# A change to a kernel

A Trainium2 kernel in raw Bass. Each change is traced through the code before it is run; then its result is given, and at the end why.

## The inputs

From the reference program:

~~~python
kernel_name = 'mk_flamingo_gated_d1_seqx_r4_d77ec5'
~~~

The reference program's inputs, by name, type and shape:

~~~text
x: float32 [4, 512, 512]
itok_BxS_13_99985: int32 [4, 512]
ctx_2048: float32 [4, 512, 512]
g_xattn: float32 [1]
g_ffn: float32 [1]
L0_ffn_w_gate: float32 [2048, 512]
L0_ffn_w_up: float32 [2048, 512]
L0_ffn_w_down: float32 [512, 2048]
~~~

## The kernel

This version passes the check below. Parts that the changes do not touch are left out, as marked.

~~~python
from contextlib import ExitStack
import concourse.bass as bass
from concourse import mybir
F32 = mybir.dt.float32
F32R = mybir.dt.float32r
BF16 = mybir.dt.bfloat16
I32 = mybir.dt.int32
ALU = mybir.AluOpType
ACT = mybir.ActivationFunctionType
AX_X = mybir.AxisListType.X
P = 128
T = 2048
D = 512
F = 2048
E = 4
NT = T // P
DC = D // P
FC = F // P
NQ = F // 512
VOCAB = 25000
PER_EXPERT = VOCAB // E
NI = NT + E - 1
N_LEAD = NT - 3
LN_EPS = 1e-5
Q_EPS = 1e-5
QB = 128.0
MAGIC = 12582912.0
HAD_SCALE = float(F) ** -0.5
C_ID, C_H, C_TRI, C_ONE, C_IOTA = 0, P, 2 * P, 3 * P, 4 * P
C_TOK, C_ROW = 5 * P, 5 * P + NT
C_PART, C_N = 5 * P + 2 * NT, 5 * P + 2 * NT + 4
def ds(i, n=1):
    return bass.ds(i, n)
class Steps:
    def __init__(self, eng, sem, base=0):
        self.eng, self.sem, self.base, self.n = eng, sem, base, 0
    def did(self, ins):
        ins.then_inc(self.sem, 1)
        self.n += 1
        return self.n
    def wait(self, number=None):
        self.eng.wait_ge(self.sem, self.base + (self.n if number is None else number))
def gated_moe_bitnet_kernel(nc, x, ids, ctxt, wgate, wup, wdown, gates, consts, out):
    with ExitStack() as persistent:
        def sb(name, shape, dt, stack=persistent):
            return stack.enter_context(nc.sbuf_tensor(name, shape, dt))
        def sem(name):
            return persistent.enter_context(nc.semaphore(name))
# ... lines 49 to 91 left out
        xn = scratch[:, 0:2, :]
        sil = scratch[:, 2, :]
        act = scratch[:, 3, :]
        xT_hi = sb("xT_hi", [P, D], F32R, early)
        xT_lo = sb("xT_lo", [P, D], F32R, early)
        aT_hi = sb("aT_hi", [P, D], F32R, early)
        aT_lo = sb("aT_lo", [P, D], F32R, early)
        idt = sb("idt", [P, NT], I32, early)
        member = sb("member", [P, E, NT], F32, early)
        total = sb("total", [P, E * NT], F32, early)
        incl = sb("incl", [P, E * NT], F32, early)
        excl = sb("excl", [P, E * NT], F32, early)
        place = sb("place", [P, E, NT], F32, early)
        pos = sb("pos", [P, NT], F32, early)
        pos_i = sb("pos_i", [P, NT], I32, early)
        hi_i = sb("hi_i", [P, NT], I32, early)
        lo_i = sb("lo_i", [P, NT], I32, early)
        hi_f = sb("hi_f", [P, NT], F32, early)
        lo_f = sb("lo_f", [P, NT], BF16, early)
        iota_bf = sb("iota_bf", [P, P], BF16, early)
        pick_part = sb("pick_part", [P, NT, 2, NT], BF16, early)
        order_part = sb("order_part", [P, 2, NT], F32, early)
        start = sb("start", [P, E + 1], F32, early)
        start_i = sb("start_i", [P, E], I32, early)
        cut_i = sb("cut_i", [P, E], I32, early)
        cut = sb("cut", [P, E], F32, early)
        cut_row = sb("cut_row", [P, E], F32, early)
        cut_place = sb("cut_place", [P, E], F32, early)
        tile_e = sb("tile_e", [P, NT], F32, early)
        place_e = sb("place_e", [P, NT], F32, early)
        base_mask = sb("base_mask", [P, NT], F32, early)
        cut_mask = sb("cut_mask", [P, 3, 4], F32, early)
        weight = sb("weight", [P, NI], F32, early)
        tile_tab = sb("tile_tab", [P, NI], I32, early)
        exp_tab = sb("exp_tab", [P, NI], I32, early)
        early.close()
        late = ExitStack()
        xqT = sb("xqT", [P, 2, DC, P], BF16, late)
        sg = sb("sg", [P, 2, 512], F32, late)
        prod = sb("prod", [P, 2, FC, P], F32, late)
        bfly = sb("bfly", [P, FC, P], F32, late)
        mixed = sb("mixed", [P, 2, FC, P], F32, late)
        mT = sb("mT", [P, 2, 4, P], F32, late)
        y = sb("y", [P, 2, F], F32, late)
        yq = sb("yq", [P, 2, F], BF16, late)
        yqT = sb("yqT", [P, 2, 4, P], BF16, late)
        ymax_part = sb("ymax_part", [P, 2, 3], F32, late)
        ymax = sb("ymax", [P, 2], F32, late)
        yamax = sb("yamax", [P, 2], F32, late)
        yrec = sb("yrec", [P, 2], F32, late)
        yqs = sb("yqs", [P, 2], F32, late)
        yqs_minus = sb("yqs_minus", [P, 2], F32, late)
        out_s = sb("out_s", [P, NT], F32, late)
        res = sb("res", [P, 2, D], F32, late)
        late.close()
        bank = [persistent.enter_context(nc.psum_tensor(f"bank{b}", [P, 512], F32)) for b in range(8)]
        ps_xT, ps_h, ps_aT, ps_y, ps_rank, ps_order, ps_wsum = (bank[b] for b in (0, 1, 2, 3, 4, 5, 6))
        ps_y_last = bank[4]
        ps_gate, ps_up, ps_mT, ps_had, ps_yT, ps_down, ps_xqT = bank[0], (bank[1], bank[2]), *bank[3:8]
        yT_bf, xqT_bf = (b_[:, 0:D // 2].bitcast(BF16).rearrange("p (b m) -> p b m", m=P) for b_ in (ps_yT, ps_xqT))
        end_mT, end_had, end_yT, end_down = (ps_mT, ps_gate), (ps_had, ps_up[0]), (yT_bf, xqT_bf), (ps_down, ps_up[1])
        in_ids, in_small = sem("in_ids"), sem("in_small")
        in_slot = [sem(f"in_slot{c}") for c in range(4)]
        gathered = [sem(f"gathered{t}") for t in range(7)]
        dve_step, pool_step, act_step = sem("dve_step"), sem("pool_step"), sem("act_step")
        member_set, rank_done, picks_set, order_done, order_set = map(
            sem, ("member_set", "rank_done", "picks_set", "order_done", "order_set"))
        tables_set, tanh_done, id_bf_set = sem("tables_set"), sem("tanh_done"), sem("id_bf_set")
        ct_hi_set, ct_lo_set = sem("ct_hi_set"), sem("ct_lo_set")
        stats_set, rstd_set, xn_set = sem("stats_set"), sem("rstd_set"), sem("xn_set")
        xT_done, xT_hi_set, xT_lo_set = sem("xT_done"), sem("xT_hi_set"), sem("xT_lo_set")
        h_done, sil_set, act_set = sem("h_done"), sem("sil_set"), sem("act_set")
        aT_done, aT_hi_set, aT_lo_set = sem("aT_done"), sem("aT_hi_set"), sem("aT_lo_set")
        y_done, item_done = sem("y_done"), sem("item_done")
        wabs_set, wsum_done = sem("wabs_set"), sem("wsum_done")
        wclip_set, wq_set = sem("wclip_set"), sem("wq_set")
        fstats_set, frstd_set, xq_set = sem("fstats_set"), sem("frstd_set"), sem("xq_set")
        xamax_set, factors_set, xn2_set, xqs_set, xround_set = map(
            sem, ("xamax_set", "factors_set", "xn2_set", "xqs_set", "xround_set"))
        factor_c_set = sem("factor_c_set")
        pick_tile_set, row_picks_set = sem("pick_tile_set"), sem("row_picks_set")
        top_set, xrec_set, yamax_set, yrec_set = map(sem, ("top_set", "xrec_set", "yamax_set", "yrec_set"))
        xqT_done, xqT_set = sem("xqT_done"), sem("xqT_set")
        gate_done, up_done, sg_set, prod_set = sem("gate_done"), sem("up_done"), sem("sg_set"), sem("prod_set")
        mixed_set, mT_done, mT_set = sem("mixed_set"), sem("mT_done"), sem("mT_set")
        had_done, y_set = sem("had_done"), sem("y_set")
        yqs_set, yround_set, yq_set, yq_end_set = map(
            sem, ("yqs_set", "yround_set", "yq_set", "yq_end_set"))
        yT_done, yqT_set, down_done, res_set = sem("yT_done"), sem("yqT_set"), sem("down_done"), sem("res_set")
        stored = [sem("stored0"), sem("stored1")]
        res_free = sem("res_free")
        block = persistent.enter_context(nc.Block())
        W_DRAM = (wgate, wup, wdown)
        @block.sync
        def _(sp):
            sp.dma_start(idt[:, :], ids).then_inc(in_ids, 16)
            sp.dma_start(cst[:, :], consts).then_inc(in_small, 16)
            sp.dma_start(gate_in[:, :], gates).then_inc(in_small, 16)
            for e in range(E):
                sp.dma_start(stage[:, e, :], ctxt[:, e, :]).then_inc(in_slot[e], 16)
            for w in range(3):
                for c in range(4):
                    if w == 0:
                        sp.wait_ge(ct_lo_set, c + 1)
                    else:
                        sp.wait_ge(wq_set, 4 * (w - 1) + c + 1)
                    sp.dma_start(stage[:, c, :], W_DRAM[w][:, c, :]).then_inc(in_slot[c], 16)
        @block.gpsimd
        def _(pool):
            nc.gpsimd.memset(neg_half[:, :], -0.5).then_inc(pool_step, 1)
            nc.gpsimd.nop().then_inc(res_free, 1)
            nc.gpsimd.nop().then_inc(res_free, 1)
            pool.wait_ge(order_set, 1)
            n = 1
            def gather(t):
                pool.indirect_dma_start(out=xs[:, t, :], out_offset=None, in_=x,
                                        in_offset=bass.IndirectOffsetOnAxis(ap=order[:, t:t + 1], axis=0),
                                        bounds_check=T - 1).then_inc(gathered[min(t, 6)], 16)
            def item_scale(k, n):
                b = k % 2
                pool.wait_ge(stats_set, k + 1)
                nc.gpsimd.tensor_scalar(item_var[:, b:b + 1], item_mv[:, b, 1:2], 1.0, LN_EPS, ALU.mult,
                                        ALU.add).then_inc(pool_step, 1)
                pool.wait_ge(pool_step, n + 1)
                nc.gpsimd.tensor_tensor(item_rstd[:, b:b + 1], item_var[:, b:b + 1], neg_half[:, :],
                                        ALU.pow).then_inc(rstd_set, 1)
                return n + 1
            for t in range(4):
                gather(t)
            n = item_scale(0, n)
            gather(4)
# ... lines 223 to 228 left out
            for k in range(3, NI):
                n = item_scale(k, n)
            def ffn_scale(t, n):
                b = t % 2
                pool.wait_ge(fstats_set, t + 1)
                nc.gpsimd.tensor_scalar(ffn_var[:, b:b + 1], ffn_mv[:, b, 1:2], 1.0, LN_EPS, ALU.mult,
                                        ALU.add).then_inc(pool_step, 1)
                pool.wait_ge(pool_step, n + 1)
                nc.gpsimd.tensor_tensor(ffn_rstd[:, b:b + 1], ffn_var[:, b:b + 1], neg_half[:, :],
                                        ALU.pow).then_inc(pool_step, 1)
                pool.wait_ge(pool_step, n + 2)
                nc.gpsimd.tensor_scalar(ffn_shift[:, b:b + 1], ffn_mv[:, b, 0:1], ffn_rstd[:, b:b + 1], -1.0,
                                        ALU.mult, ALU.mult).then_inc(frstd_set, 1)
                return n + 2
            def x_int_scale(t):
                b = t % 2
                pool.wait_ge(xrec_set, t + 1)
                nc.gpsimd.tensor_scalar(xqs[:, b:b + 1], xrec[:, b:b + 1], QB, 1.0, ALU.mult,
                                        ALU.mult).then_inc(xqs_set, 1)
            def y_int_scale(t):
                b = t % 2
                pool.wait_ge(yamax_set, t + 1)
                nc.gpsimd.tensor_scalar(out_s[:, t:t + 1], yamax[:, b:b + 1], down_c[:, :], 1.0, ALU.mult, ALU.mult)
                pool.wait_ge(yrec_set, t + 1)
                nc.gpsimd.tensor_scalar(yqs[:, b:b + 1], yrec[:, b:b + 1], up_s[:, t:t + 1], QB, ALU.mult,
                                        ALU.mult).then_inc(yqs_set, 1)
            def ffn_factors(t):
                b = t % 2
                pool.wait_ge(xamax_set, t + 1)
                if t >= 2:
                    pool.wait_ge(sg_set, NQ * (t - 1))
                nc.gpsimd.tensor_scalar(gate_s[:, b:b + 1], xamax[:, b:b + 1], gate_c[:, :], 1.0, ALU.mult, ALU.mult)
                nc.gpsimd.tensor_scalar(up_s[:, t:t + 1], xamax[:, b:b + 1], up_c[:, :], 1.0, ALU.mult,
                                        ALU.mult).then_inc(factors_set, 1)
            n = ffn_scale(0, n)
            n = ffn_scale(1, n)
            x_int_scale(0)
            pool.wait_ge(factor_c_set, 1)
            ffn_factors(0)
            for t in range(NT + 4):
                if 3 <= t <= NT:
                    y_int_scale(t - 3)
                if t + 1 < NT:
                    ffn_factors(t + 1)
                    x_int_scale(t + 1)
                if t >= 4:
                    r = t - 4
                    pool.wait_ge(res_set, r + 1)
                    pool.indirect_dma_start(out=out, in_=res[:, r % 2, :], in_offset=None,
                                            out_offset=bass.IndirectOffsetOnAxis(ap=order[:, r:r + 1], axis=0),
                                            bounds_check=T - 1).then_inc(stored[r % 2], 16)
                    if r >= 1:
                        pool.wait_ge(stored[(r - 1) % 2], 16 * ((r - 1) // 2 + 1))
                        pool.nop().then_inc(res_free, 1)
                if t + 2 < NT:
                    n = ffn_scale(t + 2, n)
            pool.wait_ge(stored[0], 16 * (NT // 2))
            pool.wait_ge(stored[1], 16 * (NT // 2))
        @block.tensor
        def _(pe):
            def f32_transposes(bank_, src, done):
                for c in range(4):
                    last = nc.tensor.transpose(bank_[:, c * P:(c + 1) * P], src(c), ident)
                last.then_inc(done, 1)
            pe.wait_ge(in_small, 32)
            pe.wait_ge(member_set, 1)
            m = member[:, :, :].rearrange("p e t -> p (e t)")
            nc.tensor.matmul(ps_rank[:, 0:64], cst[:, C_TRI:C_TRI + P], m, start=True, stop=True)
            nc.tensor.matmul(ps_order[:, 64:128], cst[:, C_ONE:C_ONE + P], m, start=True,
                             stop=True).then_inc(rank_done, 1)
            pe.wait_ge(picks_set, 1)
            pe.wait_ge(row_picks_set, 1)
            for t in range(NT):
                last = nc.tensor.matmul(ps_wsum[:, 0:2 * NT], pick_row[:, t, :],
                                        pick_part[:, t, :, :].rearrange("p a t -> p (a t)"),
                                        start=(t == 0), stop=(t == NT - 1))
            last.then_inc(order_done, 1)
            def expert_of(k):
                return pe.value_load(exp_tab[0:1, ds(k)], min_val=0, max_val=E - 1)
            def product(bank_, lhs_hi, lhs_lo, e, done):
                last = None
                for c in range(DC):
                    cols = slice(c * P, (c + 1) * P)
                    for n, (l, r) in enumerate(((lhs_hi, ct_hi), (lhs_hi, ct_lo), (lhs_lo, ct_hi))):
                        last = nc.tensor.matmul(bank_[:, :], l[:, cols], r[:, ds(e * DC + c), :],
                                                start=(c == 0 and n == 0), stop=(c == DC - 1 and n == 2))
                last.then_inc(done, 1)
            def x_transposes(k, b):
                pe.wait_ge(xn_set, k + 1)
                f32_transposes(ps_xT, lambda c: xn[:, b, c * P:(c + 1) * P], xT_done)
            def up_product(k, b, first=False):
                e = expert_of(k)
                pe.wait_ge(ct_hi_set, e + 1)
                pe.wait_ge(ct_lo_set, e + 1)
                pe.wait_ge(xT_hi_set, k + 1)
                pe.wait_ge(xT_lo_set, k + 1)
                if not first:
                    pe.wait_ge(act_set, k)
                product(ps_h, xT_hi[:, :], xT_lo[:, :], e, h_done)
            def a_transposes(k):
                pe.wait_ge(act_set, k + 1)
                f32_transposes(ps_aT, lambda c: act[:, c * P:(c + 1) * P], aT_done)
            def down_product(k, bank_=ps_y):
                e = expert_of(k)
                pe.wait_ge(aT_hi_set, k + 1)
                pe.wait_ge(aT_lo_set, k + 1)
                product(bank_, aT_hi[:, :], aT_lo[:, :], e, y_done)
# ... lines 336 to 340 left out
            def round_(w, last=False):
                for i in range(6):
                    k = w * 6 + (i + 1)
                    up_product(k, (i + 1) % 2)
                    if i == 2:
                        pe.wait_ge(wabs_set, w * 4 + 4)
                        nc.tensor.matmul(ps_wsum[:, 0:4], cst[:, C_ONE:C_ONE + P],
                                         wabs[:, :], start=True, stop=True).then_inc(wsum_done, 1)
                    if not (last and i == 5):
                        x_transposes(k + 1, i % 2)
                    down_product(k - 1)
                    a_transposes(k)
            with pe.Fori(0, 2) as w:
                round_(w)
            round_(2, last=True)
            def x_int_transposes(t, b):
                pe.wait_ge(xq_set, t + 1)
                for c in range(DC):
                    last = nc.tensor.transpose(xqT_bf[:, c, :], xq[:, b, c * P:(c + 1) * P], ident_bf[:, :])
                last.then_inc(xqT_done, 1)
            def gate_up(t, b, n):
                if n == 0:
                    pe.wait_ge(xqT_set, t + 1)
                q = t * NQ + n
                if not (isinstance(q, int) and q == 0):
                    pe.wait_ge(sg_set, q)
                for c in range(DC):
                    last = nc.tensor.matmul(ps_gate[:, :], xqT[:, b, c, :],
                                            wq[:, 0, c * F + 512 * n:c * F + 512 * (n + 1)],
                                            start=(c == 0), stop=(c == DC - 1))
                last.then_inc(gate_done, 1)
                if not (isinstance(q, int) and q < 2):
                    pe.wait_ge(prod_set, q - 1)
                for c in range(DC):
                    last = nc.tensor.matmul(ps_up[n % 2][:, :], xqT[:, b, c, :],
                                            wq[:, 1, c * F + 512 * n:c * F + 512 * (n + 1)],
                                            start=(c == 0), stop=(c == DC - 1))
                last.then_inc(up_done, 1)
            def mix_transposes(t, b, n, bank_):
                if n % 2 == 0:
                    pe.wait_ge(mixed_set, t * 2 + (n // 2 + 1))
                f32_transposes(bank_, lambda c: mixed[:, b, 4 * n + c, :], mT_done)
            def hadamard(t, n, bank_):
                pe.wait_ge(mT_set, t * NQ + n + 1)
                for c in range(4):
                    last = nc.tensor.matmul(bank_[:, c * P:(c + 1) * P], mT[:, n % 2, c, :], had, start=True, stop=True)
                last.then_inc(had_done, 1)
            def y_transposes(t, b, m, bank_, end=False):
                if end:
                    pe.wait_ge(yq_end_set, (t - (NT - 2)) * NQ + (m + 1))
                else:
                    pe.wait_ge(yq_set, t * NQ + (m + 1))
                for g in range(4):
                    block_ = m * 4 + g
                    last = nc.tensor.transpose(bank_[:, g, :], yq[:, b, block_ * P:(block_ + 1) * P], ident_bf[:, :])
                last.then_inc(yT_done, 1)
            def down_product_int(t, m, bank_):
                pe.wait_ge(yqT_set, t * NQ + (m + 1))
                for g in range(4):
                    block_ = m * 4 + g
                    last = nc.tensor.matmul(bank_[:, :], yqT[:, m % 2, g, :], wq[:, 2, block_ * D:(block_ + 1) * D],
                                            start=(m == 0 and g == 0), stop=(m == 3 and g == 3))
                last.then_inc(down_done, 1)
            def body(t, b, gu=True, had_=True, down=True, down_last=True, xt=True):
                for n in range(NQ):
                    y_quarter, t_down, b_down = (down, t - 3, 1 - b) if n >= 2 else (down_last, t - 4, b)
                    m = (n - 2) % NQ
                    if had_:
                        mix_transposes(t - 2, b, n, ps_mT)
                    if y_quarter:
                        y_transposes(t_down, b_down, m, yT_bf)
                    if gu:
                        if isinstance(t, int) and t == 0 and n == 1:
                            pe.wait_ge(aT_lo_set, NI)
                        gate_up(t, b, n)
                    if xt and n == 3:
                        x_int_transposes(t + 1, 1 - b)
                    if had_:
                        q = (t - 2) * NQ + n
                        if not (isinstance(q, int) and q == 0):
# ... lines 421 to 426 left out
            def tail():
                A, B, C = NT - 3, NT - 2, NT - 1
# ... lines 429 to 464 left out
            for t in range(NT - 2, NT + 1):
                body(t, t % 2, gu=t < NT, xt=t < NT - 1)
            tail()
        @block.scalar
        def _(act_e):
# ... lines 470 to 480 left out
            def x_upper(k, b):
                act_e.wait_ge(xT_done, k + 1)
                nc.scalar.activation(xT_hi[:, :], ps_xT[:, :], ACT.Copy).then_inc(xT_hi_set, 1)
            def silu_h(k):
                act_e.wait_ge(h_done, k + 1)
                nc.scalar.activation(sil, ps_h[:, :], ACT.Silu).then_inc(sil_set, 1)
            def a_upper(k):
                act_e.wait_ge(aT_done, k + 1)
                nc.scalar.activation(aT_hi[:, :], ps_aT[:, :], ACT.Copy).then_inc(aT_hi_set, 1)
            def weight_abs(w, c):
                act_e.wait_ge(in_slot[c], w * 16 + 32)
                nc.scalar.activation(wq[:, 2, c * F:(c + 1) * F], stage[:, c, :], ACT.Abs,
                                     accum_out=wabs[:, c:c + 1]).then_inc(wabs_set, 1)
            def weight_round(w, c):
                act_e.wait_ge(wclip_set, w * 4 + (c + 1))
                act_e.wait_ge(ct_hi_set, E)
                nc.scalar.activation(wq[:, ds(w), c * F:(c + 1) * F].rearrange("p a n -> p (a n)"),
                                     stage[:, c, :], ACT.Copy, bias=-MAGIC).then_inc(wq_set, 1)
# ... lines 499 to 502 left out
            def ln_normalise(t, b):
                act_e.wait_ge(frstd_set, t + 1)
                act_e.wait_ge(ct_hi_set, E)
                nc.scalar.activation(xn2[:, b, :], xs[:, ds(t), :].rearrange("p a n -> p (a n)"), ACT.Identity,
                                     scale=ffn_rstd[:, b:b + 1], bias=ffn_shift[:, b:b + 1]).then_inc(xn2_set, 1)
            def ln_round(t, b):
                act_e.wait_ge(xqs_set, t + 1)
                nc.scalar.activation(xn2[:, b, :], xn2[:, b, :], ACT.Copy, bias=MAGIC,
                                     scale=xqs[:, b:b + 1]).then_inc(xround_set, 1)
            def x_int_evacuate(t, b):
                act_e.wait_ge(xqT_done, t + 1)
                nc.scalar.activation(xqT[:, b, :, :], xqT_bf[:, :, :], ACT.Copy).then_inc(xqT_set, 1)
# ... lines 515 to 537 left out
            def y_round(b, m):
                quarter = y[:, b, 512 * m:512 * (m + 1)]
                nc.scalar.activation(quarter, quarter, ACT.Copy, bias=MAGIC,
                                     scale=yqs[:, b:b + 1]).then_inc(yround_set, 1)
            def mT_evacuate(t, n, bank_):
                q = t * NQ + n
                act_e.wait_ge(mT_done, q + 1)
                if not (isinstance(q, int) and q < 2):
                    act_e.wait_ge(had_done, q - 1)
                nc.scalar.activation(mT[:, n % 2, :, :].rearrange("p c m -> p (c m)"), bank_[:, :],
                                     ACT.Copy).then_inc(mT_set, 1)
            def yqT_evacuate(t, m, bank_):
                q = t * NQ + m
                act_e.wait_ge(yT_done, q + 1)
                if not (isinstance(q, int) and q < 2):
                    act_e.wait_ge(down_done, q - 1)
                nc.scalar.activation(yqT[:, m % 2, :, :], bank_[:, :, :], ACT.Copy, scale=-1.0,
                                     bias=QB - 1).then_inc(yqT_set, 1)
            def y_evacuate(t, b, n, bank_):
                act_e.wait_ge(had_done, t * NQ + n + 1)
                nc.scalar.activation(y[:, b, 512 * n:512 * (n + 1)], bank_[:, :], ACT.Copy).then_inc(y_set, 1)
            def y_cut(t, b, m):
                act_e.wait_ge(yround_set, t * NQ + m + 1)
                nc.scalar.activation(yq[:, b, 512 * m:512 * (m + 1)], y[:, b, 512 * m:512 * (m + 1)], ACT.Relu,
                                     scale=-1.0, bias=relu_top[:, :]).then_inc(yq_set, 1)
            def body(t, b, gu=True, had_=True, rnd=True, rnd_last=True, down=True, down_last=True, xt=True):
                for n in range(NQ):
                    rounding, t_rnd, b_rnd = (rnd, t - 3, 1 - b) if n >= 1 else (rnd_last, t - 4, b)
                    m = (n - 1) % NQ
                    if had_:
                        mT_evacuate(t - 2, n, ps_mT)
                    if down if n >= 2 else down_last:
                        yqT_evacuate(t - 3 if n >= 2 else t - 4, (n - 2) % NQ, yT_bf)
                    if rounding and n != 1:
                        y_round(b_rnd, m)
                    if gu:
                        q = t * NQ + n
                        act_e.wait_ge(gate_done, q + 1)
                        if not (isinstance(q, int) and q < 2):
                            act_e.wait_ge(prod_set, q - 1)
                        if n == 0:
                            act_e.wait_ge(factors_set, t + 1)
                        nc.scalar.activation(sg[:, n % 2, :], ps_gate[:, :], ACT.Silu,
                                             scale=gate_s[:, b:b + 1]).then_inc(sg_set, 1)
                    if rounding and n == 1:
# ... lines 583 to 594 left out
            def tail():
                A, B, C = NT - 3, NT - 2, NT - 1
# ... lines 597 to 608 left out
                for t in (B, C):
                    for m in range(1 if t == B else 0, NQ):
                        yqT_evacuate(t, m, end_yT[m % 2])
            act_e.wait_ge(top_set, 1)
# ... lines 613 to 618 left out
            for t in range(NT - 2, NT + 1):
                body(t, t % 2, gu=t < NT, xt=t < NT - 1)
            tail()
        @block.vector
        def _(dve):
            tt, ts, stt = nc.vector.tensor_tensor, nc.vector.tensor_scalar, nc.vector.scalar_tensor_tensor
            st = Steps(dve, dve_step)
            nc.vector.memset(relu_top[:, :], MAGIC + QB - 1).then_inc(top_set, 1)
# ... lines 627 to 630 left out
            st.wait()
            st.did(ts(member[:, 0, :], member[:, 1, :], -1.0, 1.0, ALU.mult, ALU.add))
            for e in range(1, E - 1):
                last = tt(member[:, e, :], member[:, e, :], member[:, e + 1, :], ALU.subtract)
            last.then_inc(member_set, 1)
            def ct_lower(e):
                dve.wait_ge(ct_hi_set, e + 1)
                hi = ct_hi[:, e * DC:(e + 1) * DC, :].rearrange("p c n -> p (c n)")
                lo = ct_lo[:, e * DC:(e + 1) * DC, :].rearrange("p c n -> p (c n)")
                tt(lo, stage[:, e, :], hi.bitcast(F32), ALU.subtract).then_inc(ct_lo_set, 1)
            dve.wait_ge(in_small, 32)
            nc.vector.tensor_copy(ident_bf[:, :], ident).then_inc(id_bf_set, 1)
# ... lines 643 to 645 left out
            st.wait()
            st.did(nc.vector.tensor_tensor_scan(excl[:, :], incl[:, :], total[:, :], 0.0, ALU.mult, ALU.add))
            st.wait()
            st.did(tt(excl[:, :], excl[:, :], total[:, :], ALU.subtract))
            st.wait()
            pl = place[:, :, :].rearrange("p e t -> p (e t)")
            st.did(tt(pl, ps_rank[:, 0:64], excl[:, :], ALU.add))
            st.wait()
            st.did(tt(pl, pl, member[:, :, :].rearrange("p e t -> p (e t)"), ALU.mult))
            st.wait()
            st.did(nc.vector.tensor_reduce(pos[:, :], place[:, :, :].rearrange("p e t -> p t e"), AX_X, ALU.add))
            st.wait()
            st.did(nc.vector.tensor_copy(pos_i[:, :], pos[:, :]))
# ... lines 659 to 664 left out
            st.wait()
            tt(pick_tile[:, :, :], cst[:, C_IOTA:C_IOTA + NT].unsqueeze(1).to_broadcast([P, NT, NT]),
               hi_f[:, :].unsqueeze(2).to_broadcast([P, NT, NT]), ALU.is_equal).then_inc(pick_tile_set, 1)
            st.did(tt(pick_row, iota_bf[:, :].unsqueeze(1).to_broadcast([P, NT, P]),
                      lo_f[:, :].unsqueeze(2).to_broadcast([P, NT, P]), ALU.is_equal))
            dve.wait_ge(pick_tile_set, 1)
            tt(pick_part[:, :, 0, :], pick_tile[:, :, :],
               cst[:, C_IOTA:C_IOTA + NT].unsqueeze(2).to_broadcast([P, NT, NT]), ALU.mult).then_inc(picks_set, 1)
            dve.wait_ge(order_done, 1)
            st.did(nc.vector.tensor_copy(order_part[:, :, :].rearrange("p a t -> p (a t)"), ps_wsum[:, 0:2 * NT]))
            st.wait()
            stt(order[:, :], order_part[:, 0, :], float(P), order_part[:, 1, :], ALU.mult,
                ALU.add).then_inc(order_set, 1)
            ct_lower(0)
            row0 = cst[:, C_ROW:C_ROW + NT]
# ... lines 680 to 689 left out
            for e in range(2, E):
                st.wait()
                st.did(stt(tile_e[:, :], row0, start[:, e:e + 1], tile_e[:, :], ALU.is_ge, ALU.add))
                st.did(stt(place_e[:, :], places, start[:, e:e + 1], place_e[:, :], ALU.is_ge, ALU.add))
            st.wait()
            st.did(tt(base_mask[:, :], place_e[:, :], tile_e[:, :], ALU.is_equal))
            st.did(ts(cut[:, :], cut_i[:, :], float(NT - 1), None, ALU.min))
            st.wait()
            st.did(ts(cut_row[:, :], cut[:, :], float(P), None, ALU.mult))
            st.wait()
            st.did(ts(cut_place[:, :], cut_row[:, :], part, None, ALU.add))
            st.wait()
            st.did(tt(cut_mask[:, :, 0], cut_place[:, 1:E], start[:, 1:E], ALU.is_ge))
            st.did(tt(cut_mask[:, :, 1], cut_place[:, 1:E], start[:, 2:E + 1], ALU.is_lt))
            st.did(tt(cut_mask[:, :, 2], cut_row[:, 1:E], start[:, 1:E], ALU.not_equal))
            st.wait()
            st.did(tt(cut_mask[:, :, 3], cut_mask[:, :, 0], cut_mask[:, :, 1], ALU.mult))
            st.wait()
            st.did(tt(cut_mask[:, :, 3], cut_mask[:, :, 3], cut_mask[:, :, 2], ALU.mult))
            st.wait()
            dve.wait_ge(tanh_done, 1)
            g = tanh_g[:, 0:1]
            L, X = N_LEAD, N_LEAD + E - 1
# ... lines 713 to 723 left out
            def tile_of(k):
                if isinstance(k, int) and k < N_LEAD:
                    return k
                return dve.value_load(tile_tab[0:1, ds(k)], min_val=0, max_val=NT - 1)
            def rows(tau):
                return xs[:, ds(tau), :].rearrange("p a n -> p (a n)")
            def stats(k, b, s, tau=None):
                tau = tile_of(k) if tau is None else tau
                s.did(nc.vector.bn_stats(item_stats[:, b, :], rows(tau)))
                s.wait()
                nc.vector.memset(spacer[:, :], 0.0)
                nc.vector.bn_aggr(item_mv[:, b, :], item_stats[:, b, :]).then_inc(stats_set, 1)
            def normalise(k, b, tau=None):
                tau = tile_of(k) if tau is None else tau
                dve.wait_ge(rstd_set, k + 1)
                dve.wait_ge(stats_set, k + 1)
                ts(xn[:, b, :], rows(tau), item_mv[:, b, 0:1], item_rstd[:, b:b + 1], ALU.subtract,
                   ALU.mult).then_inc(xn_set, 1)
            def x_lower(k, b):
                dve.wait_ge(xT_hi_set, k + 1)
                tt(xT_lo[:, :], ps_xT[:, :], xT_hi[:, :].bitcast(F32), ALU.subtract).then_inc(xT_lo_set, 1)
            def act_mul(k):
                dve.wait_ge(sil_set, k + 1)
                tt(act, ps_h[:, :], sil, ALU.mult).then_inc(act_set, 1)
            def a_lower(k):
                dve.wait_ge(aT_hi_set, k + 1)
                tt(aT_lo[:, :], ps_aT[:, :], aT_hi[:, :].bitcast(F32), ALU.subtract).then_inc(aT_lo_set, 1)
            def update(k, bank_=ps_y, tau=None):
                tau = tile_of(k) if tau is None else tau
                dve.wait_ge(y_done, k + 1)
                stt(rows(tau), bank_[:, :], weight[:, ds(k)], rows(tau), ALU.mult, ALU.add).then_inc(item_done, 1)
            dve.wait_ge(gathered[0], 16)
            stats(0, 0, st)
# ... lines 757 to 770 left out
            def ln_stats(t, b, s):
                s.did(nc.vector.bn_stats(ffn_stats[:, b, :], rows(t)))
            def ln_aggregate(t, b, s):
                s.wait()
                nc.vector.memset(spacer[:, :], 0.0)
                nc.vector.bn_aggr(ffn_mv[:, b, :], ffn_stats[:, b, :]).then_inc(fstats_set, 1)
            def ln_max(t, b, s):
                dve.wait_ge(xn2_set, t + 1)
                return s.did(nc.vector.tensor_reduce(xmax[:, b:b + 1], xn2[:, b, :], AX_X, ALU.max,
                                                     apply_absolute_value=True))
            def ln_clip(b, s, max_step):
                s.wait(max_step)
                ts(xamax[:, b:b + 1], xmax[:, b:b + 1], Q_EPS, None, ALU.max).then_inc(xamax_set, 1)
            def ln_reciprocal(t, b):
                dve.wait_ge(xamax_set, t + 1)
                nc.vector.reciprocal(xrec[:, b:b + 1], xamax[:, b:b + 1]).then_inc(xrec_set, 1)
            def ln_quantise(t, b):
                dve.wait_ge(xround_set, t + 1)
                ts(xq[:, b, :], xn2[:, b, :], MAGIC, QB - 1, ALU.subtract, ALU.min).then_inc(xq_set, 1)
            def round_(w, s, last=False):
                for i in range(6):
# ... lines 792 to 797 left out
                    def clip_above(c):
                        return s.did(ts(stage[:, c, :], stage[:, c, :], wscale[:, ds(w)], 1.0, ALU.mult, ALU.min))
                    if i >= 3:
                        clip_step = clip_above(c)
                    act_mul(k)
                    if last and i == 5:
                        ln_quantise(0, 0)
                    else:
                        x_lower(k + 1, 1 - b)
                    if i == 2:
                        dve.wait_ge(wsum_done, w + 1)
                        s.did(nc.vector.tensor_reduce(wsum[:, ds(w)], ps_wsum[:, 0:4], AX_X, ALU.add))
                        s.wait()
                        s.did(ts(wmean[:, ds(w)], wsum[:, ds(w)], 1.0 / (D * F), Q_EPS, ALU.mult, ALU.max))
# ... lines 812 to 827 left out
                    if i >= 2:
                        s.wait(clip_step)
                        ts(stage[:, c, :], stage[:, c, :], -1.0, MAGIC, ALU.max, ALU.add).then_inc(wclip_set, 1)
                    if not (last and i >= 4):
                        normalise(k + 2, b, tau_next)
                    if last and i == 5:
                        a_lower(k)
                    update(k - 1, tau=tau_update)
                    if not (last and i == 5):
                        a_lower(k)
                    if last and i == 4:
                        step = ln_max(0, 0, s)
                        ln_clip(0, s, step)
                        ln_reciprocal(0, 0)
                    if last and i == 3:
                        s.did(ts(gate_c[:, :], wmean[:, 0:1], 1.0 / QB, None, ALU.mult))
                        s.did(ts(up_c[:, :], wmean[:, 1:2], HAD_SCALE / QB, None, ALU.mult))
                        ts(down_c[:, :], wmean[:, 2:3], tanh_g[:, 1:2], 1.0 / QB, ALU.mult,
                           ALU.mult).then_inc(factor_c_set, 1)
                dve.wait_ge(item_done, w * 6 + 6)
            base, per = st.n, 6 + 3 + 4
            with dve.Fori(0, 2) as w:
                s = Steps(dve, dve_step, w * per + base)
                round_(w, s)
                assert s.n == per
            st.n += 2 * per
            round_(2, st, last=True)
            dve.wait_ge(wq_set, 12)
            def y_max(t, b, part, quarters, s):
                first, end = quarters
                dve.wait_ge(y_set, t * NQ + end)
                return s.did(nc.vector.tensor_reduce(ymax_part[:, b, part:part + 1], y[:, b, 512 * first:512 * end],
                                                     AX_X, ALU.max, apply_absolute_value=True))
            def y_max_all(b, s, part_step, parts=2):
                s.wait(part_step)
                return s.did(nc.vector.tensor_reduce(ymax[:, b:b + 1], ymax_part[:, b, 0:parts], AX_X, ALU.max))
            def y_clip(t, b, s, max_step):
                dve.wait_ge(factors_set, t + 1)
                s.wait(max_step)
                ts(yamax[:, b:b + 1], ymax[:, b:b + 1], up_s[:, ds(t)], Q_EPS, ALU.mult, ALU.max).then_inc(yamax_set, 1)
            def y_reciprocal(t, b):
                dve.wait_ge(yamax_set, t + 1)
                nc.vector.reciprocal(yrec[:, b:b + 1], yamax[:, b:b + 1]).then_inc(yrec_set, 1)
            def multiply(t, b, n):
                dve.wait_ge(sg_set, t * NQ + (n + 1))
                dve.wait_ge(up_done, t * NQ + (n + 1))
                tt(prod[:, b, 4 * n:4 * n + 4, :].rearrange("p c m -> p (c m)"), ps_up[n % 2][:, :],
                   sg[:, n % 2, :], ALU.mult).then_inc(prod_set, 1)
            def butterfly(b, n, half):
                src = (prod[:, b, :, :], bfly[:, :, :], prod[:, b, :, :], bfly[:, :, :])[n]
                dst = (bfly[:, :, :], prod[:, b, :, :], bfly[:, :, :], mixed[:, b, :, :])[n]
                src, dst = (a.rearrange("p (g two h) m -> p g two (h m)", two=2, h=2 ** n) for a in (src, dst))
                return tt(dst[:, :, half], src[:, :, 0], src[:, :, 1], ALU.subtract if half else ALU.add)
            def finish(t, b, bank_=ps_down):
                dve.wait_ge(down_done, t * NQ + NQ)
                dve.wait_ge(res_free, t + 1)
                stt(res[:, b, :], bank_[:, :], out_s[:, ds(t)], rows(t), ALU.mult, ALU.add).then_inc(res_set, 1)
            def body(t, b, s, gu=True, bf=True, ym=True, rnd=True, fin=True, ln=True, ln2=True):
                o = 1 - b
                for n in range(NQ):
                    if ln and n == 2:
                        ln_reciprocal(t + 1, o)
                    if rnd and n == 0 and gu:
                        y_step = y_max(t - 3, o, 1, (2, 4), s)
                    if bf:
                        if n == 0:
                            dve.wait_ge(prod_set, (t - 1) * NQ + NQ)
                        else:
                            s.wait(bfly_step)
                        if n == 3:
                            if not (isinstance(t, int) and t < 3):
                                dve.wait_ge(mT_done, (t - 3) * NQ + NQ)
                            butterfly(o, n, 0).then_inc(mixed_set, 1)
                        else:
                            s.did(butterfly(o, n, 0))
                    if rnd and n == 0 and not gu:
                        y_step = y_max(t - 3, o, 1, (2, 4), s)
                    if rnd and n == 1:
                        y_reciprocal(t - 3, o)
                    if ln and n == 3:
                        ln_quantise(t + 1, o)
                    if fin and n == 2:
                        finish(t - 4, b)
                    if bf:
                        if n == 3:
                            butterfly(o, n, 1).then_inc(mixed_set, 1)
                        else:
                            bfly_step = s.did(butterfly(o, n, 1))
                    if rnd and n == 0:
                        y_step = y_max_all(o, s, y_step)
                    if ln and n == 1:
                        max_step = ln_max(t + 1, o, s)
                    if ln2 and n == 3:
                        ln_stats(t + 2, b, s)
                    if ym and n == 2:
                        y_max(t - 2, b, 0, (0, 2), s)
                    if gu:
                        late = isinstance(t, int) and t == 1
                        if late and n == 1:
                            update(NI - 1, ps_y_last)
                            multiply(t, b, 0)
                        if not (late and n == 0):
                            multiply(t, b, n)
                    if ln and n == 1:
                        ln_clip(o, s, max_step)
                    if ln2 and n == 3:
                        ln_aggregate(t + 2, b, s)
                    if rnd and n == 0:
                        y_clip(t - 3, o, s, y_step)
            def y_integers(t, b, m):
                quarter = y[:, b, 512 * m:512 * (m + 1)]
                st.did(ts(quarter, quarter, yqs_minus[:, b:b + 1], MAGIC, ALU.mult, ALU.add))
                st.wait()
                ts(yq[:, b, 512 * m:512 * (m + 1)], quarter, MAGIC - (QB - 1), 0.0, ALU.subtract,
                   ALU.max).then_inc(yq_end_set, 1)
            def tail():
                A, B, C = NT - 3, NT - 2, NT - 1
                for t in (B, C):
                    parts = ((0, 2), (2, 4)) if t == B else ((0, 2), (2, 3), (3, 4))
                    for part, quarters in enumerate(parts):
                        step = y_max(t, t % 2, part, quarters, st)
                    step = y_max_all(t % 2, st, step, len(parts))
                    y_clip(t, t % 2, st, step)
                    y_reciprocal(t, t % 2)
                    dve.wait_ge(yrec_set, t + 1)
                    b = t % 2
                    st.did(ts(yqs_minus[:, b:b + 1], yrec[:, b:b + 1], up_s[:, t:t + 1], -QB, ALU.mult, ALU.mult))
                    st.did(ts(out_s[:, t:t + 1], yamax[:, b:b + 1], down_c[:, :], None, ALU.mult))
                    st.wait()
                    for m in range(NQ):
                        y_integers(t, t % 2, m)
                    if t == B:
                        finish(A, A % 2, end_down[0])
                finish(B, B % 2, end_down[0])
                finish(C, C % 2, end_down[1])
            def flags(t):
                return dict(gu=t < NT, bf=1 <= t <= NT, ym=2 <= t < NT, rnd=3 <= t, fin=4 <= t,
                            ln=t < NT - 1, ln2=t < NT - 2)
            for t in range(4):
                before = st.n
                body(t, t % 2, st, **flags(t))
                if t == 1:
                    dve.wait_ge(item_done, NI)
            base, per = st.n, st.n - before
            with dve.Fori(2, NT // 2 - 1) as pair:
                for b in range(2):
                    t = pair * 2
# ... lines 975 to 981 left out
def constants():
# ... lines 983 to 994 left out
    c[:, C_PART] = np.arange(P)
    return c
def kernel(x, itok_BxS_13_99985, ctx_2048, g_xattn, g_ffn, L0_ffn_w_gate, L0_ffn_w_up, L0_ffn_w_down):
    import numpy as np
    import concourse.bacc as bacc
    from concourse.bass_utils import run_bass_kernel_spmd
    def rows_in_chunks(a, parts):
        return a.reshape(parts, P, -1).transpose(1, 0, 2)
    x = np.asarray(x)
    shape = x.shape
    ctx_t = np.asarray(ctx_2048).transpose(0, 2, 1)
    arrays = {
# ... lines 1007 to 1010 left out
        "wup_dram": rows_in_chunks(np.asarray(L0_ffn_w_up).T, DC),
        "wdown_dram": rows_in_chunks(np.asarray(L0_ffn_w_down).T, FC).reshape(P, 4, 4 * D),
        "gates_dram": np.tile(np.concatenate([np.asarray(g_xattn), np.asarray(g_ffn)]), (P, 1)),
        "consts_dram": constants(),
# ... lines 1015 to 1017 left out
    aps = [nc.dram_tensor(n, a.shape, mybir.dt.from_np(a.dtype), kind="ExternalInput").ap()
           for n, a in arrays.items()]
    out = nc.dram_tensor("out_dram", (T, D), F32, kind="ExternalOutput").ap()
    gated_moe_bitnet_kernel(nc, *aps, out)
    r = run_bass_kernel_spmd(nc, [arrays], core_ids=[0])
    return r.results[0]["out_dram"].reshape(shape)
~~~

## The check

Each version is built for the chip and then run in the instruction-level simulator with its race detector on. The run must end, and the outputs must be finite and agree with the reference within bounds. A version can fail by a data race, a semaphore race, a deadlock, NaN or inf, wrong values, a read of memory that it has not written, or a refusal by the build. The simulator fills memory that was never written with NaN and refuses most reads of bytes that still belong to an earlier tile.

## Change 1, to the kernel above

~~~diff
--- before.py
+++ after.py
@@ -128,7 +128,7 @@
         late = ExitStack()
         xqT = sb("xqT", [P, 2, DC, P], BF16, late)
         sg = sb("sg", [P, 2, 512], F32, late)
-        prod = sb("prod", [P, 2, FC, P], F32, late)
+        wide = sb("wide", [P, 2, 3, FC // 2, P], F32, late)
         bfly = sb("bfly", [P, FC, P], F32, late)
         mixed = sb("mixed", [P, 2, FC, P], F32, late)
         mT = sb("mT", [P, 2, 4, P], F32, late)
@@ -180,6 +180,7 @@
         yT_done, yqT_set, down_done, res_set = sem("yT_done"), sem("yqT_set"), sem("down_done"), sem("res_set")
         stored = [sem("stored0"), sem("stored1")]
         res_free = sem("res_free")
+        diff_set, sum_done = sem("diff_set"), sem("sum_done")
         block = persistent.enter_context(nc.Block())
         W_DRAM = (wgate, wup, wdown)
         @block.sync
@@ -265,7 +266,13 @@
             x_int_scale(0)
             pool.wait_ge(factor_c_set, 1)
             ffn_factors(0)
+            def half_sum(t):
+                b = t % 2
+                pool.wait_ge(diff_set, t + 1)
+                pool.dma_start(wide[:, b, 0, :, :], wide[:, b, 1, :, :], accum_op=ALU.add).then_inc(sum_done, 16)
             for t in range(NT + 4):
+                if 1 <= t <= NT:
+                    half_sum(t - 1)
                 if 3 <= t <= NT:
                     y_int_scale(t - 3)
                 if t + 1 < NT:
@@ -871,13 +878,18 @@
             def multiply(t, b, n):
                 dve.wait_ge(sg_set, t * NQ + (n + 1))
                 dve.wait_ge(up_done, t * NQ + (n + 1))
-                tt(prod[:, b, 4 * n:4 * n + 4, :].rearrange("p c m -> p (c m)"), ps_up[n % 2][:, :],
-                   sg[:, n % 2, :], ALU.mult).then_inc(prod_set, 1)
+                tt(wide[:, b, n // 2, 4 * (n % 2):4 * (n % 2) + 4, :].rearrange("p c m -> p (c m)"),
+                   ps_up[n % 2][:, :], sg[:, n % 2, :], ALU.mult).then_inc(prod_set, 1)
+            def half_difference(t, b):
+                dve.wait_ge(prod_set, t * NQ + NQ)
+                tt(wide[:, b, 2, :, :], wide[:, b, 0, :, :], wide[:, b, 1, :, :], ALU.subtract).then_inc(diff_set, 1)
             def butterfly(b, n, half):
-                src = (prod[:, b, :, :], bfly[:, :, :], prod[:, b, :, :], bfly[:, :, :])[n]
-                dst = (bfly[:, :, :], prod[:, b, :, :], bfly[:, :, :], mixed[:, b, :, :])[n]
-                src, dst = (a.rearrange("p (g two h) m -> p g two (h m)", two=2, h=2 ** n) for a in (src, dst))
-                return tt(dst[:, :, half], src[:, :, 0], src[:, :, 1], ALU.subtract if half else ALU.add)
+                halves = wide[:, b, 0:3:2, :, :]
+                flat = bfly[:, :, :].rearrange("p (a c) m -> p a c m", a=2)
+                last = mixed[:, b, :, :].rearrange("p (a c) m -> p a c m", a=2)
+                src, dst = ((halves, flat), (flat, halves), (halves, last))[n - 1]
+                src, dst = (a.rearrange("p a (g two h) m -> p a g two (h m)", two=2, h=2 ** (n - 1)) for a in (src, dst))
+                return tt(dst[:, :, :, half], src[:, :, :, 0], src[:, :, :, 1], ALU.subtract if half else ALU.add)
             def finish(t, b, bank_=ps_down):
                 dve.wait_ge(down_done, t * NQ + NQ)
                 dve.wait_ge(res_free, t + 1)
@@ -889,9 +901,9 @@
                         ln_reciprocal(t + 1, o)
                     if rnd and n == 0 and gu:
                         y_step = y_max(t - 3, o, 1, (2, 4), s)
-                    if bf:
-                        if n == 0:
-                            dve.wait_ge(prod_set, (t - 1) * NQ + NQ)
+                    if bf and n >= 1:
+                        if n == 1:
+                            dve.wait_ge(sum_done, t * 16)
                         else:
                             s.wait(bfly_step)
                         if n == 3:
@@ -908,7 +920,7 @@
                         ln_quantise(t + 1, o)
                     if fin and n == 2:
                         finish(t - 4, b)
-                    if bf:
+                    if bf and n >= 1:
                         if n == 3:
                             butterfly(o, n, 1).then_inc(mixed_set, 1)
                         else:
@@ -932,6 +944,8 @@
                         ln_clip(o, s, max_step)
                     if ln2 and n == 3:
                         ln_aggregate(t + 2, b, s)
+                    if gu and n == 3:
+                        half_difference(t, b)
                     if rnd and n == 0:
                         y_clip(t - 3, o, s, y_step)
             def y_integers(t, b, m):
~~~

### Trace

**Step 1. The diff, hunk by hunk.**
- `prod` [P, 2, 16, 128] F32 (16 KiB a partition) becomes `wide` [P, 2, 3, 8, 128] F32 (24 KiB). The `late` tensors after it move up by 8 KiB.
- New semaphores `diff_set` and `sum_done`.
- Pool: `half_sum(t)` waits `diff_set`, then issues an accumulating DMA of slot 1 into slot 0, adding 16 to `sum_done`; it opens trips 1..NT.
- `multiply` writes quarter n to `wide[:, b, n // 2, 4 * (n % 2):...]`.
- `half_difference` waits `prod_set`, writes slot 2 = slot 0 - slot 1, and increments `diff_set`.
- `butterfly` runs for n = 1..3 only, between `halves` (slots 0 and 2), `bfly` and `mixed`.
- DVE body: the `prod_set` wait at n = 0 becomes a `sum_done` wait at n = 1; two `s.did` butterflies per body go.
- DVE body: `half_difference(t, b)` comes at n = 3 after `ln_aggregate`.

**Step 2. Names and space.** No printed line still reads `prod`. The printed `late` tensors sum to about 80 KiB before the change: 2 + 4 + 16 + 8 + 16 + 4 + 16 + 8 + 2 + 4, plus small ones. Afterwards they take about 88 KiB. The allocations on lines 49 to 91 are left out, so the total with the persistent tensors cannot be formed.

**Step 3. Is the transform the same?** The old strides were h = 1, 2, 4, 8 over 16 chunks. Quarter n holds chunks 4n..4n+3; n = 0, 1 fill slot 0 and n = 2, 3 fill slot 1. Chunk c and chunk c + 8 therefore sit at the same index of slots 0 and 1. The h = 8 stage now comes first: the sum goes into slot 0, the difference into slot 2. The remaining stages use h = 2^(n-1) = 1, 2, 4 inside each half. These stages commute, and the destination `(a c)` with a = 2 restores the order 0..15. Only fp32 rounding order changes.

**Step 4. Operand legality.** For n = 1 the source view is [P, 2, 4, 128]: three free dims with steps 2048, 256 and 1. The partition step stays in dim 0. The Trainium skill's DVE scalar-operand page describes the tensor_tensor layout as three 3-D patterns, while its SBUF page counts the partitions separately from the step/count pairs. Three free dims fit. Both inputs span all partitions, so the start quadrants agree. The DMA copies F32 [128, 8, 128] to the same shape, with no cast and no PSUM, from `pool`. The skill's DMA page ties accumulation during DMA to GpSimd, and this is GpSimd.

**Step 5. Can the accumulate meet another access to its bytes?** The accumulate reads its destination and writes it later, so everything else must stay off slot 0. For t = 0, multiplies 0..3 raise `prod_set` to 4; `half_difference` waits 0 * 4 + 4 = 4, reads slots 0 and 1, and sets `diff_set` to 1 on completion. Pool waits 1 and then issues. The difference's reads and all four products have therefore finished. DVE touches slot 0 of that buffer again at body 1, n = 1, after `sum_done` reaches 16. Slot 1 is rewritten by multiply(2, 2), still later on DVE. At t = 1 the delayed `multiply(1, 0)` goes to buffer 1, which the DMA does not touch. The wait `t * 16` closes this.

**Step 6. Does slot 2 have a completed writer before n = 1 reads it?** `sum_done` rises only after the DMA, which followed `diff_set`, which is the completion of `half_difference`. The chain is transitive through Pool.

**Step 7. Can `sum_done` be met by the wrong increments?** DMA t needs `diff_set` t + 1, which DVE produces at the end of body t, after passing `sum_done >= 16t` at n = 1. Only one DMA is in flight on this semaphore. Pool issues `half_sum(15)` at t = 16, and DVE body 16 (`bf=1 <= t <= NT`) waits 256 = 16 * 16. `gu` yields sixteen differences, matching sixteen sums.

**Step 8. Does Pool now block something DVE needs?** Pool trip 1 waits for the end of DVE body 0. Body 0 needs `xround_set` 2, which needs `xqs_set` 2 from `x_int_scale(1)` in trip 0; `factors_set` 1 precedes the loop. In trip 3, `half_sum(2)` waits for the end of body 2; `y_int_scale(0)` then waits body 3, n = 0. The reciprocal for it sits behind the `sum_done` 48 wait, whose DMA was already issued.
For a general trip t, body t - 1 needs `res_free` t - 4; after trip t - 1 the count is t - 3. `ffn_scale` at the end of trip t - 1 waits for `ln_aggregate`, which precedes `half_difference` in body t - 1. No cycle is found in the printed lines.

**Step 9. Step counts and buffer reuse.** Does losing two `s.did` upset the loop? `per = st.n - before` is measured from body 3, so it follows. `bfly_step` is set at n = 1 before its first wait at n = 2. Each n waits on the second half's step, covering both: n = 2 overwrites `halves` after n = 1 finished reading, and n = 3 reads after n = 2 landed. `bfly` is read at n = 2, its result awaited at n = 3, and rewritten in the next body. `y_max` and `y_max_all` keep their own step wait.

**Step 10. Do the moved addresses disturb `early` tensors?** `late` reuses `early` space, and `update(NI - 1, ps_y_last)` comes only at body 1, n = 1. Relative to the start of `late`, the first difference writes 14..18 KiB during body 0, where the old `prod` had buffer 1, written after that update. `bfly` moves from 22..30 to 30..38 KiB and is first written before the update.
Would either hit something that the last down product or the update still reads? The `early` tensors on lines 49 to 91 and the place of `down_product(NI - 1)` on PE are left out. Should that product precede gate_up(0, 3), the `up_done` chain orders both writes after its reads. The printed lines show neither a collision nor its absence; this remains the open risk.

**Step 11. Weighing.** No printed line shows a fault. The riskiest new access is the accumulating DMA into slot 0, closed by `pool.wait_ge(diff_set, t + 1)` before it and `dve.wait_ge(sum_done, t * 16)` after it. The overlay of step 10 would be a data race if it went wrong. The forecast is a pass.

Verdict before the run: it passes the check (chance of passing: 68 in 100).

### Result

The version failed with a data race.

~~~text
RaceCondition: Single-core race (core 0)
READ(mixed) without proper synchronization with prior op WRITE(mixed) which is DVE instruction #281, but this READ is only synchronized with DVE instructions through #280.
Prior Instruction I-5285 : DVE TensorTensor out=[dt.float32@mixed_set+512:[[4096, 128], [1024, 2], [1, 512]]] in=[dt.float32@wide_set:[[6144, 128], [2048, 2], [1, 512]], dt.float32@wide_set+512:[[6144, 128], [2048, 2], [1, 512]]] op=AluOpType.subtract  update:S[mixed_set]++1
Current Instruction I-2625 :  PE Matmult out=[dt.float32@bank3_set:[[512, 128], [1, 128]]] in=[dt.float32@cst_set:[[676, 128], [1, 128]], dt.float32@mixed_set+512:[[4096, 128], [1, 128]]] start_tensor_calc=True stop_tensor_calc=True is_transpose=True tile_size=(128, 128) tile_position=(0, 0) 
~~~

## Trying a fix

The message names a DVE subtract that writes `mixed` at element 512 in two runs of 512, 1024 apart: chunks 4..7 and 12..15. The PE transpose reads chunk 4, the first of n = 1, but is synchronised only through DVE #280, the instruction before that subtract. Formerly the last `butterfly` stage had h = 8, so its first half filled chunks 0..7, and `mix_transposes` waited `mixed_set` only at n = 0 and n = 2. The change's `h=2 ** (n - 1)` makes the last stride 4: the sum fills quarters 0 and 2, the difference quarters 1 and 3. Quarter 1 therefore needs the second increment, `t * 2 + 2`, before its read. Mending the PE wait suffices and keeps the new stage order; putting h = 8 last would undo the change.

~~~diff
--- before.py
+++ after.py
@@ -385,6 +385,6 @@
                 last.then_inc(up_done, 1)
             def mix_transposes(t, b, n, bank_):
-                if n % 2 == 0:
-                    pe.wait_ge(mixed_set, t * 2 + (n // 2 + 1))
+                if n < 2:
+                    pe.wait_ge(mixed_set, t * 2 + (n + 1))
                 f32_transposes(bank_, lambda c: mixed[:, b, 4 * n + c, :], mT_done)
             def hadamard(t, n, bank_):
~~~

Quarter 0 waits for the sum and quarter 1 for the difference; quarters 2 and 3 follow both on PE. Two increments per tile remain. The earlier second wait should not deadlock: between the two last-stage halves DVE waits only in `ln_quantise`, whose result PE already awaits in `x_int_transposes` one body earlier. The left-out PE tail likely calls the quarters in order. The remaining risk is the `late` overlay of step 10, so a pass is likely, not certain. Chance of passing: 84 in 100.

The patched version passed the check.

The pass confirms that the reported read is now ordered and that nothing else in the check fails; the patched version was not run on a chip. The patch cures the fault: quarter 1 waits for the half that writes it. It keeps the whole change. The forecast's word on the tail's order rests on left-out lines.

## Why change 1 failed

Before the change the two increments of `mixed_set` published the two consecutive halves of the tile, so one wait before each half protected every read by the PE. The rule that decides the case comes from the Trainium skill's overview: engines run in parallel and only semaphores order them. A chip could therefore transpose stale chunks; no chip run shows it.

The trace in hindsight. Step 3 checked the final chunk order and closed with "Only fp32 rounding order changes", without asking which increment of `mixed_set` publishes which chunks. Step 9 followed `bfly` and `halves` and never visited `mixed`, whose reader is on another engine. No step quoted `mix_transposes`, whose lines `if n % 2 == 0` and `mixed[:, b, 4 * n + c, :]` had to be set against the new last stride.

Step 11's "No printed line shows a fault" is false, and it picked the accumulating DMA as the riskiest new access, while the one that failed was an old access whose producer had been reordered. The open overlay risk of step 10 is also in the patched version, which keeps the same layout, so the check found no race there. The recounts in steps 2, 5, 7 and 8 hold.

To carry over. When a change alters which elements are written before each increment of a semaphore, list the elements that each increment now covers and compare them with those that each reader takes after its wait, even where the reader is untouched by the diff.
